# A change to a kernel

A Trainium2 kernel in raw Bass. Each change is traced through the code before it is run; then its result is given, and at the end why.

## The inputs

From the reference program:

~~~python
kernel_name = 'mk_flamingo_gated_d1_seqx_r4_2a80f2'
~~~

The reference program's inputs, by name, type and shape:

~~~text
x: float32 [4, 512, 512]
itok_BxS_13_99985: int32 [4, 512]
ctx_2048: float32 [4, 512, 512]
g_xattn: float32 [1]
g_ffn: float32 [1]
L0_ffn_gate_w: float32 [2048, 512]
L0_ffn_gate_b: float32 [2048]
L0_ffn_val_w: float32 [2048, 512]
L0_ffn_val_b: float32 [2048]
L0_ffn_out_w: float32 [512, 2048]
L0_ffn_out_b: float32 [512]
~~~

## The kernel

This version passes the check below. Parts that the changes do not touch are left out, as marked.

~~~python
import concourse.bass as bass
from concourse import mybir
from contextlib import ExitStack
def gated_block(nc, x, token_ids, ctx_w, g_xattn, g_ffn, gate_w, gate_b, val_w, val_b, out_w, out_b, out):
    f32, f16, bf16 = mybir.dt.float32, mybir.dt.float16, mybir.dt.bfloat16
    i32, u32 = mybir.dt.int32, mybir.dt.uint32
    ALU, ACT, AX = mybir.AluOpType, mybir.ActivationFunctionType, mybir.AxisListType
    P = 128
    B, S, D = x.shape
    N = B * S
    E = ctx_w.shape[0]
    KD = D // P
    H = gate_w.shape[1] // KD
    TILES = N // P
    UNITS = TILES + E - 1
# ... lines 16 to 18 left out
    G = H // P
    EPS = 1e-5
    MAGIC = 12582912.0
    H_SCALE, W_SCALE, GU_SCALE = 64.0, 256.0, 4.0
    QMAX = 127.0
    CEIL = MAGIC * P
    OFF = 2 * N
# ... lines 26 to 42 stand in the diff
    x1_rows = nc.dram_tensor("x1_rows", (N, ROW), f32, kind="Internal").ap()
    ctx = ExitStack()
    with ctx:
        def sb(name, shape, dt):
            return ctx.enter_context(nc.sbuf_tensor(name, shape, dt))
        def sem(name):
            return ctx.enter_context(nc.semaphore(name))
        raw = sb("raw", [P, 3 * G, D], f32)
        raw_flat = raw[:, :, :].rearrange("p g d -> p (g d)")
        tern = sb("tern", [P, 3 * G, D], bf16)
        w_both = sb("w_both", [P, E * KD * D], f32)
        w_hi, w_lo = (w_both[:, i * E * KD * D // 2:(i + 1) * E * KD * D // 2].bitcast(f16).rearrange("p (n d) -> p n d", d=D)
                      for i in range(2))
        xg = sb("xg", [P, XG, D], f32)
        h_sb = sb("h_sb", [P, D], f32)
        gu_sb = sb("gu_sb", [P, D], f32)
        turned = sb("turned", [P, 4, D], f16)
        hT_hi, hT_lo, guT_hi, guT_lo = (turned[:, i, :] for i in range(4))
        x1_sb = sb("x1_sb", [P, XS, ROW], f32)
        ident32 = sb("ident32", [P, P], f32)
        ident16 = sb("ident16", [P, P], bf16)
        ones32 = sb("ones32", [P, P], f32)
        ones16 = sb("ones16", [P, P], bf16)
        before16 = sb("before16", [P, P], bf16)
        mask = sb("mask", [P, COLS + 1, E], bf16)
# ... lines 68 to 75 left out
        magic = sb("magic", [P, 2], f32)
        gates = sb("gates", [P, 2], f32)
        tanh_g = sb("tanh_g", [P, 2], f32)
        y_scale = sb("y_scale", [P, 1], f32)
        abs_sum = sb("abs_sum", [P, PAIRS], f32)
        gam = sb("gam", [P, 3], f32)
        inv_gam = sb("inv_gam", [P, 3], f32)
        out_gam = sb("out_gam", [P, 1], f32)
        gam_sum = sb("gam_sum", [P, 3], f32)
        var_eps = sb("var_eps", [P, 2, 4], f32)
        one = sb("one", [P, 1], f32)
# ... lines 87 to 99 left out
        absent = route[:, 272:272 + UNITS]
        padding = route[:, 76:80]
        shift = route[:, 300:300 + 3 * UNITS].rearrange("p (k u) -> p k u", k=3)
        place_of = route[:, 360:360 + UNITS]
# ... lines 104 to 107 left out
        iota_place = iotas[:, 128:128 + UNITS]
# ... lines 109 to 128 left out
        bias_g, bias_v, bias_o = area(H), area(H), area(D)
        g_sb = area(2 * 2 * D).rearrange("p (b d) -> p b d", b=2)
        v_sb = area(2 * 2 * D).rearrange("p (b d) -> p b d", b=2)
# ... lines 132 to 134 left out
        zq = area(H)
        zi = area(H // 2, bf16)
        ziT = area(H // 2, bf16).rearrange("p (h m) -> p h m", m=P)
        banks = ctx.enter_context(nc.psum_tensor("banks", [P, 8, D], f32))
        bank = [banks[:, i, :] for i in range(8)]
        hT_ps, a_ps, guT_ps, y_ps = bank[0:4]
        small = bank[6]
# ... lines 142 to 147 stand in the diff
        ctx_loaded = [sem(f"ctx_loaded{e}") for e in range(E)]
        raw_loaded = [sem(f"raw_loaded{n}") for n in range(12)]
        consts_made, consts32, consts16 = sem("consts_made"), sem("consts32"), sem("consts16")
        mask_made, prefix_done, hot_made, perm_done = sem("mask_made"), sem("prefix_done"), sem("hot_made"), sem("perm_done")
        route_step, gather_ready, scatter_ready, experts_ready = (
            sem("route_step"), sem("gather_ready"), sem("scatter_ready"), sem("experts_ready"))
        row_loaded, named = [sem(f"row_loaded{n}") for n in range(XT)], sem("named")
        unit_hot_made, silu_first = sem("unit_hot_made"), sem("silu_first")
        whi_made, wlo_made = sem("whi_made"), sem("wlo_made")
        tanh_made, yscale_made = sem("tanh_made"), sem("yscale_made")
        gathered = [sem(f"gathered{n}") for n in range(XG)]
        scattered = [sem(f"scattered{n}") for n in range(XS)]
# ... lines 160 to 166 stand in the diff
        y_done, x1_made = sem("y_done"), sem("x1_made")
        abs_summed, gam_done, gam_step, gam_made = sem("abs_summed"), sem("gam_done"), sem("gam_step"), sem("gam_made")
        rounded, signed = sem("rounded"), sem("signed")
        bias_loaded = sem("bias_loaded")
        x1_loaded = [sem(f"x1_loaded{n}") for n in range(XT)]
        xn_made, x_step, xs_made, xq_made, xi_made, x_turned = (
            sem("xn_made"), sem("x_step"), sem("xs_made"), sem("xq_made"), sem("xi_made"), sem("x_turned"))
        g_done, v_done, g_made, v_made, s_made, z_made, z_last = (
            sem("g_done"), sem("v_done"), sem("g_made"), sem("v_made"), sem("s_made"), sem("z_made"), sem("z_last"))
        zmax_made, z_step, zs_made, zq_made, zi_made, z_turned, z_read = (
            sem("zmax_made"), sem("z_step"), sem("zs_made"), *([sem(f"{name}{half}") for half in range(2)] for name in (
                "zq_made", "zi_made", "z_turned", "z_read")))
        xs2_made, zs2_made, outgam_made, bias_scaled = sem("xs2_made"), sem("zs2_made"), sem("outgam_made"), sem("bias_scaled")
        o_done, o_made, biased, stored = sem("o_done"), sem("o_made"), sem("biased"), [sem("stored0"), sem("stored1")]
        block = ctx.enter_context(nc.Block())
        def flat(ap):
            return ap.rearrange("p a b -> p (a b)")
        @block.sync
        def _(sp):
            sp.dma_start(tok[:, :], tok_v).then_inc(tok_loaded, 16)
            for e in range(E):
                sp.dma_start(flat(raw[:, 2 * G + KD * e:2 * G + KD * (e + 1), :]), ctx_w[e, :, :]).then_inc(ctx_loaded[e], 16)
            sp.dma_start(gates[:, 0:1], g_xattn.partition_broadcast(P)).then_inc(gates_loaded, 16)
            sp.dma_start(gates[:, 1:2], g_ffn.partition_broadcast(P)).then_inc(gates_loaded, 16)
            for q in range(3):
                sp.wait_ge(gathered[q], 16)
            for n in range(12):
                if n >= 3:
# ... lines 195 to 203 stand in the diff
                for n in range(XS):
                    sp.wait_ge(scattered[n], 16 * ((count + XS - 1 - n) // XS))
            def load_rows(t):
                if t >= XT:
                    sp.wait_ge(xn_made, t - XT + 1)
                if t >= XR:
                    sp.wait_ge(o_made, t - XR + 1)
                sp.dma_start(x1_in[:, t % XR, :], x1_rows[t * P:(t + 1) * P, :]).then_inc(x1_loaded[t % XT], 16)
            def load_tokens(t):
                if t >= XT:
                    sp.wait_ge(stored[t % 2], 16 * ((t - XT) // 2 + 1))
                sp.dma_start(row_at[:, t % XT:t % XT + 1], x1_rows[t * P:(t + 1) * P, TOKEN:ROW],
                             allow_slow_non_contiguous=True).then_inc(row_loaded[t % XT], 16)
# ... lines 217 to 221 left out
            def turn_z(t, half):
# ... lines 223 to 225 left out
                sp.dma_start_transpose(ziT[:, half * G // 2:(half + 1) * G // 2, :],
                                       zi[:, half * H // 2:(half + 1) * H // 2]).then_inc(z_turned[half], 16)
            sp.wait_ge(signed, x_frees)
            stored_units(BEFORE_EARLY)
            for t in range(EARLY):
                load_rows(t)
                load_tokens(t)
            sp.wait_ge(signed, G)
            sp.dma_start(bias_g, gate_b.partition_broadcast(P)).then_inc(bias_loaded, 16)
            sp.dma_start(bias_v, val_b.partition_broadcast(P)).then_inc(bias_loaded, 16)
            sp.dma_start(bias_o, out_b.partition_broadcast(P)).then_inc(bias_loaded, 16)
# ... lines 237 to 245 stand in the diff
                if 3 <= t < TILES - 1:
                    load_tokens(t + 1)
                if t >= 1:
                    turn_z(t - 1, 0)
                    turn_z(t - 1, 1)
                if t + 2 < TILES:
                    turn_x(t + 2)
            for n in range(2):
                sp.wait_ge(stored[n], 16 * TILES // 2)
        @block.gpsimd
        def _(pool):
# ... lines 257 to 301 left out
            def unit_rstd(j):
                pool.wait_ge(unit_aggr, j + 1)
                if j >= 2:
                    pool.wait_ge(h_made, j - 1)
                n = j % 2
                rstd_of(mean_var[:, n, 1:2], rstd[:, n:n + 1], var_eps[:, 0, n:n + 1], halves[:, 0, 0:1], halves[:, 1, 0:1], rstd_made)
            def tile_rstd(t, count):
                for i in range(count):
# ... lines 310 to 323 stand in the diff
                    pool.wait_ge(gam_made, m + 1)
                    for q in range(4):
# ... lines 326 to 331 stand in the diff
                gather(j)
            unit_rstd(0)
# ... lines 334 to 369 stand in the diff
                nc.gpsimd.tensor_tensor(v, v, bias_o, ALU.add).then_inc(biased, 1)
            def store(t):
                pool.wait_ge(o_made, t + 1)
                n = t % XT
# ... lines 374 to 399 stand in the diff
        def _(pe):
            pe.wait_ge(consts16, 3)
            pe.wait_ge(mask_made, 1)
            mask_flat = flat(mask[:, :, :])
            nc.tensor.matmul(prefix_ps, before16[:, :], mask_flat, start=True, stop=False)
            for s in range(1, COLS + 1):
                last = nc.tensor.matmul(prefix_ps[:, s * E:], ones16[:, :], mask_flat[:, 0:(COLS + 1 - s) * E],
# ... lines 407 to 409 left out
            for c in range(COLS):
                pe.wait_ge(hot_made, c + 1)
                last = nc.tensor.matmul(perm_ps, row_hot[:, c, :], unit_hot[:, 1, c, :],
                                        start=(c == 0), stop=(c == COLS - 1))
# ... lines 414 to 420 stand in the diff
                    last = nc.tensor.transpose(hT_ps[:, k * P:(k + 1) * P], h_sb[:, k * P:(k + 1) * P], ident32[:, :])
                last.then_inc(hT_done, 1)
            def expert_of(j):
                return pe.value_load(expert_row[0:1, bass.ds(j, 1)], min_val=0, max_val=(E - 1) * KD)
            def product(acc, hi, lo, e4, experts=None, between=None):
                if experts is not None:
# ... lines 427 to 435 stand in the diff
                        last = nc.tensor.matmul(acc[:, :], a[:, k * P:(k + 1) * P], flat(w[:, bass.ds(e4 + k, 1), :]),
                                                start=(k == 0 and i == 0), stop=(k == KD - 1 and i == 2))
                return last
            def turn_gu(j):
                pe.wait_ge(gu_made, j + 1)
                for k in range(KD):
                    last = nc.tensor.transpose(guT_ps[:, k * P:(k + 1) * P], gu_sb[:, k * P:(k + 1) * P], ident32[:, :])
                last.then_inc(guT_done, 1)
            def sum_gamma(m):
                pe.wait_ge(abs_summed, min(G // 2 * (m + 1), ACT_SUMS))
                if m == 2:
                    pe.wait_ge(abs_summed_dve, PAIRS - ACT_SUMS)
                pe.wait_ge(consts32, 10)
                if m:
# ... lines 450 to 464 stand in the diff
                    e4 = expert_of(j - 1)
                    pe.wait_ge(guTlo_made, j)
                    if not (isinstance(j, int) and j == 1):
                        pe.wait_ge(x1_made, j - 1)
# ... lines 469 to 475 stand in the diff
                slot(j)
            slot(UNITS - 1, after=False)
            def gate(t, n, c, pair, start=False):
                if not start:
                    pe.wait_ge(v_made, n - 1)
# ... lines 481 to 506 left out
            def ffn_slot(t, third, downs=True, start_down=False):
                pe.wait_ge(x_turned, 16 * (t + 1))
                gate(t, 2 * t, 0, third)
                val(t, 2 * t, 0, (third + 1) % 3)
                if downs:
                    down(t - 2, 0, start_down)
                gate(t, 2 * t + 1, 1, (third + 2) % 3)
                val(t, 2 * t + 1, 1, third)
                if downs:
                    down(t - 2, 1)
# ... lines 517 to 521 left out
            e4 = expert_of(UNITS - 1)
# ... lines 523 to 545 left out
        def _(act):
            act.wait_ge(consts32, 1)
            nc.scalar.activation(tanh_g[:, 0:1], one[:, :], ACT.Silu).then_inc(silu_first, 1)
            def w_high(p):
                if p % 2 == 0:
# ... lines 551 to 568 stand in the diff
            def sum_abs(p):
                act.wait_ge(raw_loaded[p // 2], 16)
                if p:
                    act.wait_ge(abs_summed, p)
                if p == G:
                    act.wait_ge(scatter_ready, 1)
                nc.scalar.activation(flat(tern[:, 2 * p:2 * p + 2, :]), flat(raw[:, 2 * p:2 * p + 2, :]), ACT.Abs,
                                     accum_out=abs_sum[:, p:p + 1]).then_inc(abs_summed, 1)
            def sign_pair(p):
                act.wait_ge(rounded, p + 1)
                nc.scalar.activation(flat(tern[:, bass.ds(2 * p, 2), :]), flat(raw[:, bass.ds(2 * p, 2), :]), ACT.Sign,
                                     bias=magic[:, 1:2]).then_inc(signed, 1)
            h_hi(0)
# ... lines 582 to 605 stand in the diff
                act.wait_ge(xs_made, t + 1)
                if not (isinstance(t, int) and t == 0):
                    act.wait_ge(xi_made, t)
                nc.scalar.activation(xq, xn, ACT.Identity, scale=flat(sc[:, bass.ds(t, 1), 2:3]),
                                     bias=magic[:, 0:1]).then_inc(xq_made, 1)
            def x_unshift(t):
                act.wait_ge(xq_made, t + 1)
                if not (isinstance(t, int) and t == 0):
                    act.wait_ge(x_turned, 16 * t)
                nc.scalar.activation(xi, xq, ACT.Identity, bias=magic[:, 1:2]).then_inc(xi_made, 1)
            def z_round(t, half, start=False):
                act.wait_ge(zs_made, t + 1)
                if not start:
                    act.wait_ge(zi_made[half], t)
                a, b = half * H // 2, (half + 1) * H // 2
# ... lines 621 to 630 stand in the diff
            def ffn_slot(t, before=True, start=False, after=True):
# ... lines 632 to 639 stand in the diff
                    x_unshift(t + 2)
# ... lines 641 to 647 stand in the diff
                ffn_slot(t)
            ffn_slot(TILES - 2, after=False)
            ffn_slot(TILES - 1, after=False)
            for half in range(2):
                z_round(TILES - 1, half)
        @block.vector
        def _(dve):
            steps = [0]
            def then(ins):
                steps[0] += 1
                ins.then_inc(route_step, 1)
                dve.wait_ge(route_step, steps[0])
# ... lines 660 to 683 left out
            for c in range(COLS):
                v.tensor_scalar(row_hot[:, c, :], iota_col, row_f[:, c:c + 1], None, ALU.is_equal).then_inc(hot_made, 1)
                if c == 0:
                    then(v.tensor_tensor(unit_hot[:, 0, :, :], iota_unit.unsqueeze(1).broadcast_to([P, COLS, UNITS]),
                                         unit_f.unsqueeze(2).broadcast_to([P, COLS, UNITS]), ALU.is_equal))
                    v.tensor_tensor(unit_hot[:, 1, :, :], unit_hot[:, 0, :, :],
                                    iota_id.unsqueeze(2).broadcast_to([P, COLS, UNITS]), ALU.mult).then_inc(unit_hot_made, 1)
            dve.wait_ge(perm_done, 1)
            v.tensor_scalar(gather_at[:, :], perm_ps, -1.0, 0.0, ALU.add, ALU.max).then_inc(gather_ready, 1)
            then(v.tensor_scalar(exp_f[:, 0, :], iota_unit, base[:, 1:2], None, ALU.is_ge))
            for k in range(2, E):
                then(v.scalar_tensor_tensor(exp_f[:, k - 1, :], iota_unit, base[:, k:k + 1],
                                            exp_f[:, k - 2, :], ALU.is_ge, ALU.add))
# ... lines 697 to 703 stand in the diff
            def norm(j):
                dve.wait_ge(rstd_made, j + 1)
                n = j % 2
                v.tensor_scalar(h_sb[:, :], unit_rows(j), mean_var[:, n, 0:1], rstd[:, n:n + 1],
                                ALU.subtract, ALU.mult).then_inc(h_made, 1)
            def unit_stats(j):
                dve.wait_ge(gathered[j % XG], j // XG * 16 + 16)
                if j:
                    dve.wait_ge(unit_aggr, j)
                v.bn_stats(bn6[:, 0, :], unit_rows(j)).then_inc(unit_bn, 1)
                dve.wait_ge(unit_bn, j + 1)
                if j >= 2:
                    dve.wait_ge(h_made, j - 1)
                v.bn_aggr(mean_var[:, j % 2, :], bn6[:, 0, :]).then_inc(unit_aggr, 1)
            def h_low(j):
                dve.wait_ge(hThi_made, j + 1)
# ... lines 720 to 726 stand in the diff
                v.scalar_tensor_tensor(guT_lo, guT_ps[:, :], GU_SCALE, guT_hi, ALU.mult, ALU.subtract).then_inc(guTlo_made, 1)
            def x1(j):
                dve.wait_ge(y_done, j + 1)
                if j >= XS:
                    dve.wait_ge(scattered[j % XS], 16 * (j // XS))
                v.scalar_tensor_tensor(x1_sb[:, j % XS, 0:D], y_ps[:, :], y_scale[:, 0:1], xg[:, j % XG, :],
                                       ALU.mult, ALU.add).then_inc(x1_made, 1)
            def x1_bn_stats(j):
                dve.wait_ge(x1_made, j + 1)
                v.bn_stats(bn6[:, 1, :], x1_sb[:, j % XS, 0:D]).then_inc(x1_bn, 1)
# ... lines 737 to 739 left out
            def gamma(m):
                dve.wait_ge(gam_done, m + 1)
                v.tensor_reduce(gam_sum[:, m:m + 1], gam_ps[:, G // 2 * m:G // 2 * (m + 1)], AX.X, ALU.add).then_inc(gam_step, 1)
                dve.wait_ge(gam_step, 2 * m + 1)
                v.tensor_scalar(gam[:, m:m + 1], gam_sum[:, m:m + 1], 1 / (H * D), 1e-5, ALU.mult, ALU.max).then_inc(gam_step, 1)
                dve.wait_ge(gam_step, 2 * m + 2)
                v.reciprocal(inv_gam[:, m:m + 1], gam[:, m:m + 1]).then_inc(gam_made, 1)
            def padding_before():
                then(v.tensor_tensor(padding, ceiled, prefix_ps[:, COLS * E:(COLS + 1) * E], ALU.subtract))
                for k in range(1, E):
                    v.tensor_scalar(shift[:, k - 1, :], iota_unit, base[:, k:k + 1], padding[:, k - 1:k], ALU.is_ge, ALU.mult)
                then(v.tensor_scalar(absent, perm_ps, 0.5, float(OFF), ALU.is_lt, ALU.mult))
                then(v.tensor_tensor(place_of, iota_place, absent, ALU.add))
            def scatter_places():
                for k in range(1, E - 1):
                    then(v.tensor_tensor(place_of, place_of, shift[:, k - 1, :], ALU.subtract))
                v.tensor_tensor(scatter_at[:, :], place_of, shift[:, E - 2, :], ALU.subtract).then_inc(scatter_ready, 1)
            def sum_abs(p):
# ... lines 758 to 781 stand in the diff
                v.tensor_scalar(xn, of[:, 0:D], of[:, MEAN:MEAN + 1], of[:, RSTD:RSTD + 1],
                                ALU.subtract, ALU.mult).then_inc(xn_made, 1)
            def x_max(t):
                dve.wait_ge(xn_made, t + 1)
                v.tensor_reduce(col(t, 0), xn, AX.X, ALU.max, apply_absolute_value=True).then_inc(x_step, 1)
            def x_gamma(t):
                dve.wait_ge(x_step, 2 * t + 1)
                v.tensor_scalar(col(t, 1), col(t, 0), 1e-5, 1 / QMAX, ALU.max, ALU.mult).then_inc(x_step, 1)
            def x_scales(t):
                dve.wait_ge(x_step, 2 * t + 2)
                v.reciprocal(col(t, 2), col(t, 1)).then_inc(xs_made, 1)
                v.tensor_scalar(col(t, 3), gam[:, 0:1], col(t, 1), None, ALU.mult).then_inc(xs2_made, 1)
                v.tensor_scalar(col(t, 4), gam[:, 1:2], col(t, 1), None, ALU.mult).then_inc(xs2_made, 1)
# ... lines 795 to 810 left out
            def z_max(t, c):
                dve.wait_ge(z_made, 2 * t + c + 1)
                v.tensor_reduce(col(t, 5 + c), z[:, t % 2, 2 * D * c:2 * D * (c + 1)], AX.X, ALU.max,
                                apply_absolute_value=True).then_inc(zmax_made, 1)
# ... lines 815 to 824 left out
            def finish(t):
# ... lines 826 to 828 left out
                dve.wait_ge(row_loaded[t % XT], 16 * (t // XT + 1))
                if t >= 2:
                    dve.wait_ge(stored[t % 2], 16 * (t // 2))
                v.scalar_tensor_tensor(y_out[:, t % 2, :], o_ps, col(t, 13), x1_in[:, t % XR, 0:D],
                                       ALU.mult, ALU.add).then_inc(o_made, 1)
            for j in range(UNITS):
                if j >= 1:
# ... lines 836 to 880 stand in the diff
            dve.wait_ge(outgam_made, 1)
            x1_aggr(UNITS - 1)
            for t in range(TILES):
# ... lines 884 to 891 stand in the diff
                    tile_norm(t + 2)
                if t >= 1:
                    z_max_both(t - 1)
                    z_gamma(t - 1)
                if 1 <= t < TILES - 2:
                    x_max(t + 2)
                if t >= 1:
                    z_scales(t - 1)
                if 1 <= t < TILES - 2:
                    x_gamma(t + 2)
# ... lines 902 to 914 stand in the diff
            dve.wait_ge(s_made, 2 * TILES)
            dve.wait_ge(v_made, 2 * TILES)
            v.tensor_tensor(z[:, t % 2, H - D:H], g_sb[:, 1, last], v_sb[:, 1, last], ALU.mult).then_inc(z_last, 1)
            finish(t - 2)
            dve.wait_ge(z_last, 1)
            z_max(t, 1)
# ... lines 921 to 943 left out
        elif name in ("L0_ffn_gate_w", "L0_ffn_val_w", "L0_ffn_out_w"):
# ... lines 945 to 951 left out
~~~

## The check

Each version is built for the chip and then run in the instruction-level simulator with its race detector on. The run must end, and the outputs must be finite and agree with the reference within bounds. A version can fail by a data race, a semaphore race, a deadlock, NaN or inf, wrong values, a read of memory that it has not written, or a refusal by the build. The simulator fills memory that was never written with NaN and refuses most reads of bytes that still belong to an earlier tile.

## Change 1, to the kernel above

~~~diff
--- before.py
+++ after.py
@@ -26,17 +26,19 @@
     XG, XT, XS = 6, 4, 3
     MEAN, RSTD, TOKEN, ROW = D, D + 1, D + 2, D + 3
     XR = 8
-    EARLY = 3
+    EARLY = 4
     BEFORE_EARLY = 13
     GAMMA_SLOT = (5, 10, 14)
     PAIRS = 3 * G // 2
-    SUMMED = (0, 2, 4, 6, 8, 11, 13, 14, 15, 16, 18, 20, 21, 21, 21, 21, 21, 21, 21)
-    ROUNDED = (0, 0, 0, 0, 0, 0, 2, 4, 6, 8, 8, 10, 12, 14, 16, 18, 20, 22, 24)
-    SIGNED = (0, 0, 0, 0, 0, 0, 1, 3, 5, 7, 8, 9, 11, 13, 15, 17, 19, 22, 24)
+    SUMMED = (0, 0, 2, 5, 8, 11, 13, 14, 15, 16, 18, 20, 21, 21, 21, 21, 21, 21, 21)
+    ROUNDED = (0, 0, 0, 0, 0, 0, 2, 4, 6, 8, 8, 10, 12, 14, 16, 18, 20, 20, 20, 22, 24)
+    SIGNED = (0, 0, 0, 0, 0, 0, 1, 3, 5, 7, 8, 9, 11, 13, 15, 17, 19, 20, 20)
     DVE_SUM = 11
     ACT_SUMS = SUMMED[-1]
     EARLY_SLOT = 15
     WARM = 22
+    PIECES = E * KD // 2
+    LOW_DVE = (E - 1) * KD // 2
     x_rows = x.rearrange("b s d -> (b s) d")
     out_rows = out.rearrange("b s d -> (b s) d")
     tok_v = token_ids.rearrange("b (q c) -> (b q) c", c=COLS)
@@ -142,6 +144,10 @@
         prefix_ps = small[:, 0:(COLS + 1) * E]
         perm_ps = small[:, 128:128 + UNITS]
         gam_ps = bank[7]
+        def a_of(j):
+            return bank[7] if isinstance(j, int) and j == 1 else a_ps
+        w_pair = [banks[:, 4:6, :], banks[:, 2:4, :], banks[:, 0:2, :], banks[:, 4:6, :],
+                  banks[:, 4:6, :], banks[:, 6:8, :]]
         ring = [banks[:, 6:8, :], banks[:, 0:2, :], banks[:, 2:4, :]]
         o_ps, xn = bank[4], bank[5]
         tok_loaded, gates_loaded = sem("tok_loaded"), sem("gates_loaded")
@@ -160,7 +166,7 @@
         rstd_made = sem("rstd_made")
         unit_bn, unit_aggr, x1_bn, x1_stats, eps_added, tile_rstds = (
             sem("unit_bn"), sem("unit_aggr"), sem("x1_bn"), sem("x1_stats"), sem("eps_added"), sem("tile_rstds"))
-        wlo_pool, w_scaled, abs_summed_dve = sem("wlo_pool"), sem("w_scaled"), sem("abs_summed_dve")
+        wlo_pool, w_scaled, w_copied, abs_summed_dve = sem("wlo_pool"), sem("w_scaled"), sem("w_copied"), sem("abs_summed_dve")
         h_made, hT_done, hThi_made, hTlo_made = sem("h_made"), sem("hT_done"), sem("hThi_made"), sem("hTlo_made")
         a_done, silu_made, gu_made = sem("a_done"), sem("silu_made"), sem("gu_made")
         guT_done, guThi_made, guTlo_made = sem("guT_done"), sem("guThi_made"), sem("guTlo_made")
@@ -195,9 +201,9 @@
                     sp.wait_ge(gathered[n % XG], 16 * (n // XG + 1))
                 m, q = n // 4, n % 4
                 if n == 8:
-                    sp.wait_ge(whi_made, E * KD // 2)
-                    sp.wait_ge(wlo_made, (E - 1) * KD // 2)
-                    sp.wait_ge(wlo_pool, KD // 2)
+                    sp.wait_ge(whi_made, PIECES)
+                    sp.wait_ge(w_copied, LOW_DVE)
+                    sp.wait_ge(wlo_pool, PIECES - LOW_DVE)
                 w = (gate_w, val_w, out_w)[m]
                 sp.dma_start(flat(raw[:, m * G + 4 * q:m * G + 4 * q + 4, :]), w[:, q * H:(q + 1) * H]).then_inc(raw_loaded[n], 16)
             def stored_units(count):
@@ -237,9 +243,6 @@
             turn_x(0)
             turn_x(1)
             stored_units(UNITS)
-            for t in range(EARLY, XT):
-                load_rows(t)
-                load_tokens(t)
             for t in range(TILES + 1):
                 if t + XT < TILES:
                     load_rows(t + XT)
@@ -310,14 +313,14 @@
                     pool.wait_ge(x1_loaded[(t + i) % XT], 16 * ((t + i) // XT + 1))
                 of = x1_in[:, t % XR:t % XR + count, RSTD]
                 rstd_of(of, of, var_eps[:, 1, 0:count], halves[:, 0, 0:count], halves[:, 1, 0:count], tile_rstds)
+            def w_low(p):
+                pool.wait_ge(w_scaled, p - LOW_DVE + 1)
+                nc.gpsimd.tensor_tensor(flat(w_lo[:, 2 * p:2 * p + 2, :]), flat(raw[:, 2 * G + 2 * p:2 * G + 2 * p + 2, :]),
+                                        flat(w_hi[:, 2 * p:2 * p + 2, :]), ALU.subtract).then_inc(wlo_pool, 1)
             def name(j):
                 if j >= XS:
                     pool.wait_ge(scattered[j % XS], 16 * (j // XS))
                 nc.gpsimd.tensor_copy(x1_sb[:, j % XS, TOKEN:ROW].bitcast(u32), gather_at[:, j:j + 1]).then_inc(named, 1)
-            def w_low(p):
-                pool.wait_ge(w_scaled, p - (E - 1) * KD // 2 + 1)
-                nc.gpsimd.tensor_tensor(flat(w_lo[:, 2 * p:2 * p + 2, :]), flat(raw[:, 2 * G + 2 * p:2 * G + 2 * p + 2, :]),
-                                        flat(w_hi[:, 2 * p:2 * p + 2, :]), ALU.subtract).then_inc(wlo_pool, 1)
             def round_pair(p):
                 m = p // (G // 2)
                 if p % (G // 2) == 0:
@@ -326,6 +329,11 @@
                         pool.wait_ge(raw_loaded[4 * m + q], 16)
                 w = flat(raw[:, 2 * p:2 * p + 2, :])
                 nc.gpsimd.tensor_scalar(w, w, inv_gam[:, m:m + 1], magic[:, 0:1], ALU.mult, ALU.add).then_inc(rounded, 1)
+            def z_pair(t, c, width=2 * D):
+                pool.wait_ge(s_made, 2 * t + c + 1)
+                pool.wait_ge(v_made, 2 * t + c + 1)
+                nc.gpsimd.tensor_tensor(z[:, t % 2, 2 * D * c:2 * D * c + width], g_sb[:, c, 0:width],
+                                        v_sb[:, c, 0:width], ALU.mult).then_inc(z_made, 1)
             pool.wait_ge(consts32, 10)
             pool.wait_ge(gather_ready, 1)
             for j in range(3):
@@ -334,36 +342,37 @@
             gather(3)
             unit_rstd(1)
             unit_rstd(2)
-            w_low((E - 1) * KD // 2)
             for j in range(UNITS + 2):
-                rounds = range(ROUNDED[j - 1], ROUNDED[j]) if 1 <= j < UNITS else range(0)
-                for p in rounds[:1]:
+                rounds = range(ROUNDED[j - 1], ROUNDED[j]) if j >= 1 else range(0)
+                early_rounds = 1 if j < UNITS else 0
+                for p in rounds[:early_rounds]:
                     round_pair(p)
+                if j == UNITS + 1:
+                    pool.wait_ge(y_done, UNITS)
+                    z_pair(0, 0)
                 if j >= 2:
                     scatter(j - 2)
                 if j + 4 < UNITS:
                     gather(j + 4)
+                if j < 2:
+                    pool.wait_ge(h_made, j + 3)
+                    w_low(LOW_DVE + j)
                 if j + 3 < UNITS:
                     unit_rstd(j + 3)
                 if 1 <= j < UNITS + 1:
                     name(j - 1)
                 if j == EARLY_SLOT:
                     tile_rstd(0, EARLY)
-                if j == 0:
-                    w_low((E - 1) * KD // 2 + 1)
-                for p in rounds[1:]:
+                if j == UNITS + 1:
+                    z_pair(0, 1)
+                for p in rounds[early_rounds:]:
                     round_pair(p)
             def unshift_z(t):
-                pool.wait_ge(zq_made[0], t + 1)
-                if t >= 1:
-                    pool.wait_ge(z_turned[0], 16 * t)
-                nc.gpsimd.tensor_scalar(zi[:, 0:H // 2], zq[:, 0:H // 2], magic[:, 1:2], one[:, 0:1],
-                                        ALU.add, ALU.mult).then_inc(zi_made[0], 1)
-            def z_pair(t, c, width=2 * D):
-                pool.wait_ge(s_made, 2 * t + c + 1)
-                pool.wait_ge(v_made, 2 * t + c + 1)
-                nc.gpsimd.tensor_tensor(z[:, t % 2, 2 * D * c:2 * D * c + width], g_sb[:, c, 0:width],
-                                        v_sb[:, c, 0:width], ALU.mult).then_inc(z_made, 1)
+                pool.wait_ge(zq_made[1], t + 1)
+                if t >= 1:
+                    pool.wait_ge(z_turned[1], 16 * t)
+                nc.gpsimd.tensor_scalar(zi[:, H // 2:H], zq[:, H // 2:H], magic[:, 1:2], one[:, 0:1],
+                                        ALU.add, ALU.mult).then_inc(zi_made[1], 1)
             def add_bias(t):
                 pool.wait_ge(xn_made, t + 1)
                 v = x1_in[:, t % XR, 0:D]
@@ -374,26 +383,22 @@
                 nc.gpsimd.indirect_dma_start(
                     out=out_rows, out_offset=bass.IndirectOffsetOnAxis(ap=row_at[:, n:n + 1].bitcast(u32), axis=0),
                     in_=y_out[:, t % 2, :], in_offset=None).then_inc(stored[t % 2], 16)
-            pool.wait_ge(y_done, UNITS)
             for t in range(TILES):
-                if t >= 1:
+                if t >= 2:
                     z_pair(t - 1, 1)
-                if t == 1:
-                    tile_rstd(3, 1)
                 if t >= 2 and t % 2 == 0 and t + 3 < TILES:
                     tile_rstd(t + 2, 2)
                 if t >= 3:
                     store(t - 3)
                 if t == 1:
                     pool.wait_ge(bias_scaled, 1)
-                    add_bias(0)
-                    add_bias(1)
-                if 1 <= t < TILES - 1:
-                    add_bias(t + 1)
-                if t >= 1:
+                if t >= 1:
+                    add_bias(t - 1)
+                if t >= 1:
+                    z_pair(t, 0)
                     unshift_z(t - 1)
-                z_pair(t, 0)
             z_pair(TILES - 1, 1, D)
+            add_bias(TILES - 1)
             for t in range(TILES - 3, TILES):
                 store(t)
         @block.tensor
@@ -414,7 +419,7 @@
             last.then_inc(perm_done, 1)
             pe.wait_ge(whi_made, 1)
             for i in range(WARM):
-                nc.tensor.matmul(xn, w_hi[:, 0, 0:P], w_hi[:, 1, :], start=True, stop=True)
+                nc.tensor.matmul(gam_ps, w_hi[:, 0, 0:P], w_hi[:, 1, :], start=True, stop=True)
             def turn_h(j):
                 pe.wait_ge(h_made, j + 1)
                 for k in range(KD):
@@ -427,9 +432,9 @@
                     pe.wait_ge(whi_made, experts * KD // 2)
                 for i, (a, w) in enumerate(((hi, w_hi), (lo, w_hi), (hi, w_lo))):
                     if i == 2 and experts is not None:
-                        pe.wait_ge(wlo_made, min(experts, E - 1) * KD // 2)
+                        pe.wait_ge(wlo_made, min(experts * KD // 2, LOW_DVE))
                         if experts == E:
-                            pe.wait_ge(wlo_pool, KD // 2)
+                            pe.wait_ge(wlo_pool, PIECES - LOW_DVE)
                     if i == 1 and between is not None:
                         between()
                     for k in range(KD):
@@ -450,15 +455,18 @@
                     pe.wait_ge(gam_made, m)
                 of = slice(G // 2 * m, G // 2 * (m + 1))
                 nc.tensor.matmul(gam_ps[:, of], ones32[:, :], abs_sum[:, of], start=True, stop=True).then_inc(gam_done, 1)
-            def slot(j, before=True, unit=True, after=True, gamma=None):
-                if before:
+            def slot(j, before=True, unit=True, after=True, gamma=None, between=None):
+                first = isinstance(j, int) and j == 1
+                if before and not first:
                     turn_gu(j - 1)
                 if unit:
                     e4 = expert_of(j)
                     pe.wait_ge(hTlo_made, j + 1)
-                    product(a_ps, hT_hi, hT_lo, e4, j + 1 if isinstance(j, int) and j < E else None).then_inc(a_done, 1)
+                    product(a_of(j), hT_hi, hT_lo, e4, j + 1 if isinstance(j, int) and j < E else None, between).then_inc(a_done, 1)
                 if gamma is not None:
                     sum_gamma(gamma)
+                if first:
+                    turn_gu(j - 1)
                 if after:
                     turn_h(j + 1)
                 if before:
@@ -469,7 +477,10 @@
                     product(y_ps, guT_hi, guT_lo, e4).then_inc(y_done, 1)
             turn_h(0)
             pe.wait_ge(experts_ready, 1)
-            slot(0, before=False)
+            def turn_second():
+                pe.wait_ge(hTlo_made, 1)
+                turn_h(1)
+            slot(0, before=False, after=False, between=turn_second)
             for j in range(1, GAMMA_SLOT[2] + 1):
                 slot(j, gamma=GAMMA_SLOT.index(j) if j in GAMMA_SLOT else None)
             with pe.Fori(GAMMA_SLOT[2] + 1, UNITS - 1) as j:
@@ -551,18 +562,36 @@
                     act.wait_ge(ctx_loaded[p // 2], 16)
                 nc.scalar.activation(flat(w_hi[:, 2 * p:2 * p + 2, :]), flat(raw[:, 2 * G + 2 * p:2 * G + 2 * p + 2, :]),
                                      ACT.Copy, scale=W_SCALE).then_inc(whi_made, 1)
-            for p in range(E * KD // 2):
-                w_high(p)
-            for p in range((E - 1) * KD // 2, E * KD // 2):
+            def w_copy(p):
+                if p == 5:
+                    act.wait_ge(scatter_ready, 1)
+                    act.wait_ge(gu_made, 2)
+                elif p == 3 or p == 4:
+                    act.wait_ge(wlo_made, 1 if p == 3 else 4)
+                nc.scalar.activation(flat(w_pair[p]), flat(raw[:, 2 * G + 2 * p:2 * G + 2 * p + 2, :]),
+                                     ACT.Copy, scale=W_SCALE).then_inc(w_copied, 1)
+            def w_scale(p):
                 act.wait_ge(whi_made, p + 1)
                 w = flat(raw[:, 2 * G + 2 * p:2 * G + 2 * p + 2, :])
                 nc.scalar.activation(w, w, ACT.Copy, scale=W_SCALE).then_inc(w_scaled, 1)
+            w_high(0)
+            w_high(1)
+            w_copy(0)
+            w_high(2)
+            w_high(3)
+            w_copy(1)
+            w_copy(2)
+            w_high(4)
+            w_high(5)
+            w_copy(3)
+            w_high(6)
+            w_high(7)
             def h_hi(j):
                 act.wait_ge(hT_done, j + 1)
                 nc.scalar.activation(hT_hi, hT_ps[:, :], ACT.Copy, scale=H_SCALE).then_inc(hThi_made, 1)
             def silu(j):
                 act.wait_ge(a_done, j + 1)
-                nc.scalar.activation(gu_sb[:, :], a_ps[:, :], ACT.Silu, scale=1 / (H_SCALE * W_SCALE)).then_inc(silu_made, 1)
+                nc.scalar.activation(gu_sb[:, :], a_of(j)[:, :], ACT.Silu, scale=1 / (H_SCALE * W_SCALE)).then_inc(silu_made, 1)
             def gu_hi(j):
                 act.wait_ge(guT_done, j + 1)
                 nc.scalar.activation(guT_hi, guT_ps[:, :], ACT.Copy, scale=GU_SCALE).then_inc(guThi_made, 1)
@@ -582,24 +611,32 @@
             act.wait_ge(gates_loaded, 32)
             act.wait_ge(silu_first, 1)
             nc.scalar.activation(tanh_g[:, :], gates[:, :], ACT.Tanh).then_inc(tanh_made, 1)
+            w_scale(6)
             def slot(j):
                 sums = range(SUMMED[j - 1], SUMMED[j]) if j else range(0)
                 signs = range(SIGNED[j - 1], SIGNED[j]) if j else range(0)
-                first_sign = 0 if sums or j >= EARLY_SLOT + 2 else 1
+                first_sign = 0 if sums or j >= EARLY_SLOT else 1
                 if j >= 1:
                     gu_hi(j - 1)
+                for p in sums[:j > 1]:
+                    sum_abs(p)
+                for p in signs[:first_sign]:
+                    sign_pair(p)
+                if j == 0:
+                    h_hi(1)
+                    w_scale(7)
+                silu(j)
+                if 0 < j < UNITS - 1:
+                    h_hi(j + 1)
+                if j == 0:
+                    w_copy(4)
+                if j == 1:
+                    w_copy(5)
+                for p in sums[j > 1:]:
+                    sum_abs(p)
                 if j >= EARLY_SLOT + 2:
                     x_round(j - EARLY_SLOT - 2)
                     x_unshift(j - EARLY_SLOT - 2)
-                for p in sums[:1]:
-                    sum_abs(p)
-                for p in signs[:first_sign]:
-                    sign_pair(p)
-                silu(j)
-                if j + 1 < UNITS:
-                    h_hi(j + 1)
-                for p in sums[1:]:
-                    sum_abs(p)
                 for p in signs[first_sign:]:
                     sign_pair(p)
             def x_round(t):
@@ -621,10 +658,10 @@
                 nc.scalar.activation(zq[:, a:b], flat(z[:, bass.ds(t % 2, 1), a:b]), ACT.Identity,
                                      scale=flat(sc[:, bass.ds(t, 1), 12:13]), bias=magic[:, 0:1]).then_inc(zq_made[half], 1)
             def unshift_z(t, start=False):
-                act.wait_ge(zq_made[1], t + 1)
+                act.wait_ge(zq_made[0], t + 1)
                 if not start:
-                    act.wait_ge(z_turned[1], 16 * t)
-                nc.scalar.activation(zi[:, H // 2:H], zq[:, H // 2:H], ACT.Identity, bias=magic[:, 1:2]).then_inc(zi_made[1], 1)
+                    act.wait_ge(z_turned[0], 16 * t)
+                nc.scalar.activation(zi[:, 0:H // 2], zq[:, 0:H // 2], ACT.Identity, bias=magic[:, 1:2]).then_inc(zi_made[0], 1)
             def silu_gate(t, c):
                 act.wait_ge(g_made, 2 * t + c + 1)
                 nc.scalar.activation(g_sb[:, c, :], g_sb[:, c, :], ACT.Silu).then_inc(s_made, 1)
@@ -632,8 +669,8 @@
                 silu_gate(t, 0)
                 if before:
                     z_round(t - 1, 0, start)
+                    unshift_z(t - 1, start)
                     z_round(t - 1, 1, start)
-                    unshift_z(t - 1, start)
                 silu_gate(t, 1)
                 if after:
                     x_round(t + 2)
@@ -641,7 +678,14 @@
             for j in range(UNITS):
                 slot(j)
             gu_hi(UNITS - 1)
-            ffn_slot(0, before=False)
+            silu_gate(0, 0)
+            x_round(2)
+            x_unshift(2)
+            sign_pair(20)
+            sign_pair(21)
+            silu_gate(0, 1)
+            sign_pair(22)
+            sign_pair(23)
             act.wait_ge(y_done, UNITS)
             ffn_slot(1, start=True)
             with act.Fori(2, TILES - 2) as t:
@@ -697,7 +741,8 @@
             v.tensor_scalar(expert_row[:, :], exp_f[0:1, E - 2, :], float(KD), None, ALU.mult).then_inc(experts_ready, 1)
             def w_low(p):
                 dve.wait_ge(whi_made, p + 1)
-                v.scalar_tensor_tensor(flat(w_lo[:, 2 * p:2 * p + 2, :]), flat(raw[:, 2 * G + 2 * p:2 * G + 2 * p + 2, :]), W_SCALE,
+                dve.wait_ge(w_copied, p + 1)
+                v.scalar_tensor_tensor(flat(w_lo[:, 2 * p:2 * p + 2, :]), flat(w_pair[p]), 1.0,
                                        flat(w_hi[:, 2 * p:2 * p + 2, :]), ALU.mult, ALU.subtract).then_inc(wlo_made, 1)
             def unit_rows(j):
                 return flat(xg[:, bass.ds(j % XG, 1), :])
@@ -720,7 +765,7 @@
                 v.scalar_tensor_tensor(hT_lo, hT_ps[:, :], H_SCALE, hT_hi, ALU.mult, ALU.subtract).then_inc(hTlo_made, 1)
             def gu(j):
                 dve.wait_ge(silu_made, j + 1)
-                v.scalar_tensor_tensor(gu_sb[:, :], a_ps[:, :], 1 / (H_SCALE * W_SCALE), gu_sb[:, :],
+                v.scalar_tensor_tensor(gu_sb[:, :], a_of(j)[:, :], 1 / (H_SCALE * W_SCALE), gu_sb[:, :],
                                        ALU.mult, ALU.mult).then_inc(gu_made, 1)
             def gu_low(j):
                 dve.wait_ge(guThi_made, j + 1)
@@ -758,24 +803,26 @@
                 dve.wait_ge(raw_loaded[p // 2], 16)
                 v.tensor_reduce(abs_sum[:, p:p + 1], flat(raw[:, 2 * p:2 * p + 2, :]), AX.X, ALU.add,
                                 apply_absolute_value=True).then_inc(abs_summed_dve, 1)
+            w_low(0)
+            w_low(1)
             padding_before()
-            scatter_places()
             unit_stats(0)
             norm(0)
             unit_stats(1)
-            w_low(0)
+            scatter_places()
             h_low(0)
             norm(1)
-            w_low(1)
+            w_low(2)
+            h_low(1)
+            w_low(3)
             unit_stats(2)
             dve.wait_ge(tanh_made, 1)
             v.tensor_scalar(y_scale[:, :], tanh_g[:, 0:1], 1 / (GU_SCALE * W_SCALE), None, ALU.mult).then_inc(yscale_made, 1)
-            w_low(2)
             dve.wait_ge(yscale_made, 1)
             def col(t, k):
                 return sc[:, t, k:k + 1]
             def tile_norm(t):
-                dve.wait_ge(tile_rstds, 1 if t < EARLY else 2 if t == EARLY else 3 + (t - XT) // 2)
+                dve.wait_ge(tile_rstds, 1 if t < EARLY else 2 + (t - EARLY) // 2)
                 if t >= 1:
                     dve.wait_ge(xq_made, t)
                 of = x1_in[:, t % XR, :]
@@ -836,45 +883,45 @@
                     gu_low(j - 1)
                 if j >= 2:
                     x1_aggr(j - 2)
-                if 0 < j < UNITS - 3:
+                if j == 2:
+                    unit_stats(4)
+                if 2 < j < UNITS - 3:
                     unit_stats(j + 3)
-                if j == EARLY_SLOT + 1:
-                    tile_norm(0)
-                if j == EARLY_SLOT + 2:
-                    x_scales(0)
                 gu(j)
-                if j + 1 < UNITS:
+                if j > EARLY_SLOT + 1:
+                    x_gamma(j - EARLY_SLOT - 2)
+                if 0 < j < UNITS - 1:
                     h_low(j + 1)
+                if j > EARLY_SLOT + 1:
+                    x_scales(j - EARLY_SLOT - 2)
+                if j == 1:
+                    unit_stats(3)
+                    w_low(4)
                 if j in GAMMA_SLOT:
                     gamma(GAMMA_SLOT.index(j))
                 if j + 2 < UNITS:
                     norm(j + 2)
-                if j == EARLY_SLOT + 1:
-                    x_max(0)
-                    x_gamma(0)
-                if j >= EARLY_SLOT + 2:
-                    if j == EARLY_SLOT + 2:
-                        tile_norm(1)
-                        x_max(1)
-                        x_gamma(1)
-                        x_scales(1)
-                if j == 0:
-                    w_low(3)
-                    unit_stats(3)
                 if j == 1:
-                    w_low(4)
+                    w_low(5)
+                if j == 2:
+                    unit_stats(5)
                 if DVE_SUM <= j < DVE_SUM + PAIRS - ACT_SUMS:
                     sum_abs(ACT_SUMS + j - DVE_SUM)
+                if j == UNITS - 1:
+                    dve.wait_ge(bias_loaded, 48)
+                    v.tensor_tensor(out_gam[:, :], gam[:, 2:3], tanh_g[:, 1:2], ALU.mult).then_inc(outgam_made, 1)
+                    v.tensor_scalar(bias_o, bias_o, tanh_g[:, 1:2], None, ALU.mult).then_inc(bias_scaled, 1)
                 if j >= 1:
                     x1(j - 1)
                     x1_bn_stats(j - 1)
-                if j == 1:
-                    w_low(5)
+                if j > EARLY_SLOT:
+                    tile_norm(j - EARLY_SLOT - 1)
+                    x_max(j - EARLY_SLOT - 1)
             gu_low(UNITS - 1)
             x1_aggr(UNITS - 2)
-            dve.wait_ge(bias_loaded, 48)
-            v.tensor_tensor(out_gam[:, :], gam[:, 2:3], tanh_g[:, 1:2], ALU.mult).then_inc(outgam_made, 1)
             pre_gate(0, 0)
+            x_gamma(2)
+            x_scales(2)
             pre_val(0, 0)
             x1(UNITS - 1)
             x1_bn_stats(UNITS - 1)
@@ -884,8 +931,6 @@
                 if t >= 1:
                     pre_gate(t, 0)
                     pre_val(t, 0)
-                if t == 0:
-                    v.tensor_scalar(bias_o, bias_o, tanh_g[:, 1:2], None, ALU.mult).then_inc(bias_scaled, 1)
                 if t >= 1:
                     z_max(t - 1, 1)
                 if 1 <= t < TILES - 2:
@@ -902,13 +947,11 @@
                 pre_gate(t, 1)
                 if 1 <= t < TILES - 2:
                     x_scales(t + 2)
-                z_max(t, 0)
+                if t >= 1:
+                    z_max(t, 0)
                 pre_val(t, 1)
                 if t == 0:
-                    tile_norm(2)
-                    x_max(2)
-                    x_gamma(2)
-                    x_scales(2)
+                    z_max(t, 0)
                 if 2 <= t < TILES - 1:
                     finish(t - 2)
             t, last = TILES - 1, slice(D, 2 * D)
~~~

### Trace

1. Hunks in the diff's order.
- Constants: `EARLY` becomes 4; new `SUMMED`/`ROUNDED`/`SIGNED`, `PIECES`, `LOW_DVE`.
- PSUM: `a_of(1)` is bank 7; `w_pair` names two-bank staging areas in banks 0 to 7.
- Semaphores: new `w_copied`.
- SP: the wait before `n == 8` uses `w_copied`; the later tile-3 load is removed.
- Pool: `w_low` after `h_made`; rounds 20 to 23 after the last units; `z_pair` earlier; `unshift_z` takes half 1; `add_bias` moves.
- PE: WARM goes to bank 7; the product waits change; `turn_second`; `turn_gu(0)` comes later.
- ACT: `w_copy` into PSUM, `w_scale`, a new slot order, signs 20 to 23 late, `unshift_z` half 0.
- DVE: `w_low` reads `w_pair`; statistics, norms and `z_max` move.

2. Sizes. `SUMMED` has 19 entries and `w_pair` has 6. `LOW_DVE = (E-1)*KD//2 = 6` fits E=4, KD=4, so PIECES=8, UNITS=19 and TILES=16. `PAIRS - ACT_SUMS = 3` with ACT_SUMS=21 gives PAIRS=24, G=16, H=2048. `ROUNDED` has 21 entries, indexed by the pool loop of 21 trips, so its last index is 20. D=512, and one bank holds 512 fp32, so a `w_pair` area of 1024 fp32 is exactly two banks.

3. Tile statistics. Does the count of `tile_rstds` still match? `tile_rstd(0, 4)` is the first, then `tile_rstd(4, 2)` at t=2, and so on up to `tile_rstd(14, 2)` at t=12. `tile_norm` waits 1 for t<4, 2 for t=4,5 and 3 for t=6,7. These agree if `rstd_of` increments once per call, as before. `var_eps` is four wide; the width of `halves` is left out. Tile 3 needs at most 4+3=7 units stored, and SP waits for 13. Closed on the printed lines.

4. Late rounds and signs. Can Pool and ACT wait on each other? Pool j=19 rounds pairs 20 and 21; j=20 does `z_pair(0, 0)`, `scatter(17+1)`, `z_pair(0, 1)`, then rounds 22 and 23. ACT does `silu_gate(0, 0)`, `x_round(2)`, `x_unshift(2)`, signs 20 and 21, `silu_gate(0, 1)`, signs 22 and 23. Signs 20/21 need `rounded` 22 from j=19, and the second gate precedes sign 22. `x_unshift(2)` needs `x_turned` 32, and SP issues `turn_x(1)` before `stored_units(UNITS)`. DVE runs `pre_val(0, 1)` before `z_max(0, 0)`, so `v_made` 2 does not depend on later pool work. No cycle.

5. Unit statistics. Order is 0, 1, 2, then 3 at j=1, 4 and 5 at j=2, then 6 to 18. Pool j=0 waits `h_made` 3, given by `norm(2)` at DVE j=0, whose `rstd_made` 3 precedes the pool loop. Pool j=1 waits `h_made` 4 from `norm(3)`, which uses `unit_rstd(3)` of pool j=0, fed by `unit_stats(3)` placed before `norm(3)`. This closes.

6. Staging reuse. `w_pair[0]`, `[3]` and `[4]` are all banks 4,5. `w_copy(3)` waits `wlo_made` 1 and `w_copy(4)` waits 4, so each earlier reader is done. `w_pair[5]` is banks 6,7: `scatter_ready` covers the reader of `perm_ps`, `gu_made` 2 the readers of `a_of(1)`. Gamma uses bank 7 only at slot 5, and `product` for unit 2 already waits `wlo_made` 6. Closed.

7. `w_pair[1]` and `[2]`. `hT_ps, a_ps, guT_ps, y_ps = bank[0:4]`, so `w_pair[1]` is guT/y and `w_pair[2] = banks[:, 0:2, :]` is hT and a. `w_low(1)` runs first on DVE, before `norm(0)`, and `turn_gu(0)` is far later, so piece 1 is safe. For piece 2, does something hold PE off banks 0 and 1 until `w_low(2)` has read?

8. DVE order: `w_low(0)`, `w_low(1)`, `padding_before()`, `unit_stats(0)`, `norm(0)`, `unit_stats(1)`, `scatter_places()`, `h_low(0)`, `norm(1)`, `w_low(2)`. PE's `turn_h(0)` waits only `pe.wait_ge(h_made, j + 1)`, which is 1, satisfied by `norm(0)`. It then writes 512 columns of bank 0. `norm(0)` follows `w_low(1)`, which waits `w_copied` 2, not 3. So ACT's `w_copy(2)`, which has no wait of its own, and PE's transposes into bank 0 are not ordered.

9. Even with `w_copy(2)` early, the bank 0 half of the staged piece is replaced by `turn_h(0)` before `w_low(2)`: `h_low(0)` stands ahead of `w_low(2)` and itself waits `hThi_made`, hence `hT_done`. Then `product(a_ps, ...)` of slot 0 waits `hTlo_made` 1 and writes bank 1; its first pass needs only `whi_made` 2. Its third pass waits `wlo_made` 2, already met by pieces 0 and 1. `turn_second` needs `h_made` 2, given by `norm(1)`, the instruction just before `w_low(2)`, and writes bank 0 again. So DVE reads banks 0,1 while PE writes them.

10. Is there any closing line? `w_low(2)` waits `whi_made` 3 and `w_copied` 3; neither concerns PE. The `turn_h` and `product` bodies as printed wait on no `wlo_made` above 2 for slot 0. The Trainium skill's PSUM page says a TensorE write beside another engine's access to one bank and quadrant is a collision, with no arbitration by the hardware. Nothing orders these accesses.

11. Consequence for values. `w_low(2)` would also form `w_lo` from transposed activations rather than scaled weights, so the values would be wrong in chunks 4 and 5, the first half of expert 1. That would show later than the race, which is present in the printed waits on every schedule.

12. Remaining changes. The z halves swap consistently: ACT uses `zq_made[0]`/`zi_made[0]`, Pool uses index 1. `add_bias(t-1)` plus the final call covers all 16 tiles. No deadlock appears ahead of the early slots.

13. Forecast: the unordered accesses to banks 0 and 1 among ACT's `w_copy(2)`, PE's `turn_h`/`product` and DVE's `w_low(2)` are met first, near the start of the run. The race detector should report them, with wrong values ranking second.

Verdict before the run: it fails with a data race (chance of passing: 3 in 100).

### Result

The version failed with a data race.

~~~text
PsumBankConflict: PSUM bank conflict (core 0): PE WRITE(banks) and the earlier Activation WRITE(banks) both use PSUM bank 0, partitions 0-31, and nothing orders them: the earlier instruction is Activation instruction #8 and engine PE is only synchronized with Activation instructions through #7.
Prior Instruction I-4377 : ACT Activation out=[dt.float32@banks_set:[[4096, 128], [1, 1024]]] in=[dt.float32@raw_set+18432:[[24576, 128], [1, 1024]], 0, 256, 0] func=ActivationFunctionType.Copy  update:S[w_copied]++1
Current Instruction I-1029 :  PE Matmult wait:S[h_made]>=1 out=[dt.float32@banks_set:[[4096, 128], [1, 128]]] in=[dt.float32@ident32_set:[[128, 128], [1, 128]], dt.float32@h_sb_set:[[512, 128], [1, 128]]] start_tensor_calc=True stop_tensor_calc=True is_transpose=True tile_size=(128, 128) tile_position=(0, 0) 
~~~

## Trying a fix

Step 8 found it: Activation #8 is `w_copy(2)`, and `h_made` 1 orders PE only through #7. `w_low(2)` must precede `norm(0)`. Additionally, `turn_second` lets `h_hi(1)` and `h_low(1)` overwrite operands of unit 0's unfinished product; `h_hi(1)` must follow `silu(0)`, which waits `a_done`.

~~~diff
--- before.py
+++ after.py
@@ -624,8 +624,7 @@
                     sign_pair(p)
                 if j == 0:
-                    h_hi(1)
                     w_scale(7)
                 silu(j)
-                if 0 < j < UNITS - 1:
+                if j < UNITS - 1:
                     h_hi(j + 1)
                 if j == 0:
@@ -808,4 +807,5 @@
             padding_before()
             unit_stats(0)
+            w_low(2)
             norm(0)
             unit_stats(1)
@@ -813,5 +813,4 @@
             h_low(0)
             norm(1)
-            w_low(2)
             h_low(1)
             w_low(3)
~~~

`norm(0)` now follows a read that waited for `w_copied` 3, so `h_made` 1 covers both the copy and the read of banks 0 and 1. `a_done` 1 covers all reads of `hT_hi` and `hT_lo` before their rewrite. No cycle appears: `w_copy(2)` has no late wait, and `silu(0)` needs only `wlo_made` 2. The main risk is a later fault in left-out aliases, such as the early load of tile 3. Chance of passing: 77 in 100.

The patched version passed the check.

The passing run fits both orderings, but only the fault in bank 0 had been reported; neither pair of edits was tested alone, and the patched version was not run on a chip. By the printed lines the patch removes both faults. In return `norm(0)` now waits for piece 2, and `h_hi(1)` for unit 0's product. A second `hT_hi`/`hT_lo` pair could spare the latter wait. "needs only `wlo_made` 2" is false: unit 0's product also needs `whi_made` 2, `hTlo_made` 1 and, through `turn_second`, `h_made` 2.

## Why change 1 failed

A staging area in PSUM needs each regular writer of its banks that comes after the staging ordered after the staging read as well as the staging write. Here the first such writer is `turn_h(0)`, whose only wait is on `norm(0)`. Before the change nothing was staged: `w_low` read `raw` in SBUF.

The same rule holds for `hT_hi` and `hT_lo`: a refill must follow the last pass that reads them. Formerly `h_hi(1)` stood after `silu(0)`.

The kernel would go wrong on a chip too. The PSUM page says colliding accesses of two engines to a bank and quadrant are not arbitrated, and colliding ACT writes are mostly dropped. Even without a collision, a late copy destroys `hT_ps` before `h_hi(0)`, and an early one is overwritten before `w_low(2)`.

The trace in hindsight. The forecast was right. Step 8 decided it.

Step 10, "Nothing orders these accesses", is too broad: `h_low(0)`, ahead of `w_low(2)`, waits for `turn_h(0)` through `hThi_made`. Step 13 lists ACT's copy and `w_low(2)` as "unordered", but `w_copied` 3 orders them.

Step 11, "from transposed activations", holds only for chunk 4 in bank 0; chunk 5 lies in bank 1, where slot 0's product writes. Its wrong values were not seen in a run.

Step 9 places `turn_second` inside the product but does not follow it to `h_hi(1)`, which rewrites `hT_hi` before the third pass reads it. No run showed that fault; it rests on the printed order.

Step 6's "only at slot 5" can mean no more than the first use: `GAMMA_SLOT` also names 10 and 14. Step 3 left `halves` open; step 4's and step 12's freedom from deadlock fits the passing run of the patched version.

To carry over. When a change borrows PSUM banks for staging, trace the first regular user of each bank that comes after the staging and find the wait that puts it after both the staging write and the staging read. A wait count reached through another engine covers only the copies counted so far. When work is moved into the middle of a product, check also what its completion lets other engines overwrite.
